# A change to a kernel

A Trainium2 kernel in raw Bass. Each change is traced through the code before it is run; then its result is given, and at the end why.

## The inputs

From the reference program:

~~~python
kernel_name = 'mk_decoder_postln_d1_seqx_r4_02fa18'
~~~

The reference program's inputs, by name, type and shape:

~~~text
x: float32 [32, 256, 256]
ctx_1024: float32 [32, 77, 256]
L0_attn_qkv_w: float32 [48, 256]
L0_attn_qkv_b: float32 [48]
L0_attn_proj_w: float32 [256, 256]
L0_attn_proj_b: float32 [256]
L0_ffn_bn_gamma: float32 [256]
L0_ffn_bn_beta: float32 [256]
L0_ffn_w_q: float32 [2048, 256]
L0_ffn_keys_p: float32 [8, 64, 2, 128]
L0_ffn_down: float32 [16384, 256]
L0_ffn_up: float32 [16384, 256]
~~~

## The kernel

This version passes the check below. Parts that the changes do not touch are left out, as marked.

~~~python
from contextlib import ExitStack
import concourse.bass as bass
from concourse import mybir
F32 = mybir.dt.float32
I32 = mybir.dt.int32
U32 = mybir.dt.uint32
ALU = mybir.AluOpType
ACT = mybir.ActivationFunctionType
AX = mybir.AxisListType
P = 128
BIG = 1e30
TINY = 1e-30
EPS = 1e-5
def decoder_layer(nc, x, xT, ctx_rows_d, ctx_cols_d, wqkvT_d, bqkv_d, projT_d, projb_d, gamma_d, beta_d, wq_d,
                  keysT_d, table_d, out_d):
    NB, S2, C = ctx_rows_d.shape
    T = x.shape[0] // NB
    NT = T // P
    CC = C // P
    HS = wqkvT_d.shape[1] // 3
    NHEAD = C // HS
    TILES = x.shape[0] // P
    KD, NPH, NK = keysT_d.shape
    NH = NPH // 2
    K = 8
    NE, W2 = table_d.shape
    NG = 4
    RG = (S2 + NG - 1) // NG
    RP = NG * RG
    W = T + 1
    assert NB == P // NG and C == T == 2 * P and W2 == 2 * C and NK == 64 and KD == P and NH == 8
    ctx = ExitStack()
    with ctx:
        def sb(name, shape, dt=F32):
            return ctx.enter_context(nc.sbuf_tensor(name, shape, dt))
        def sem(name):
            return ctx.enter_context(nc.semaphore(name))
        x1_d = nc.dram_tensor("x1_scratch", (x.shape[0], C), F32, kind="Internal").ap()
        x2_d = nc.dram_tensor("x2_scratch", (x.shape[0], C), F32, kind="Internal").ap()
        dist_d = nc.dram_tensor("dist_scratch", (NB, RP * T), F32, kind="Internal").ap()
        bank = [ctx.enter_context(nc.psum_tensor(f"bank{i}", [P, 512], F32)) for i in range(8)]
        ident = sb("ident", [P, P])
        iota_i = sb("iota_i", [P, T], I32)
        iota = sb("iota", [P, T])
        iota8 = sb("iota8", [P, K])
        causal = sb("causal", [P, NT, P])
        ones = sb("ones", [P, RP])
        fold = sb("fold", [P, NB])
        GAP = 32
        wqkv = sb("wqkv", [P, CC, 2 * GAP + HS])
        bias = sb("bias", [2 * GAP + HS, 1])
        proj = sb("proj", [P, C])
        gamma = sb("gamma", [P, CC])
        beta = sb("beta", [P, CC])
        keymap = sb("keymap", [P, CC, NPH * NK])
        bn = sb("bn", [P, CC, NB, 6])
        bn_mv = sb("bn_mv", [P, CC, 2])
        bn_scale = sb("bn_scale", [P, CC])
        bn_shift = sb("bn_shift", [P, CC])
        bn_tmp = sb("bn_tmp", [P, CC])
        eps_col = sb("eps_col", [P, 1])
# ... lines 62 to 116 left out
        pool_rests, dve_rests, act_rests = sem("pool_rests"), sem("dve_rests"), sem("act_rests")
# ... lines 118 to 126 left out
        x2T_ready = sem("x2T_ready")
        score_mm = sem("score_mm")
        scores_read = sem("scores_read")
        sel_ready = sem("sel_ready")
        place_ready = sem("place_ready")
        gate_ready = sem("gate_ready")
        valsT_mm = sem("valsT_mm")
        valsT_ready = sem("valsT_ready")
        hot_ready = sem("hot_ready")
        gated_ready = sem("gated_ready")
        a_mm = sem("a_mm")
        coef_ready = sem("coef_ready")
        h_mm = sem("h_mm")
        gel_ready = sem("gel_ready")
        out_mm = sem("out_mm")
        sum3_done = sem("sum3_done")
        var3_ready = sem("var3_ready")
        std3_ready = sem("std3_ready")
        y_ready = sem("y_ready")
        y_out = [sem(f"y_out{i}") for i in range(2)]
        early = ctx.enter_context(ExitStack())
        ctx_rows = early.enter_context(nc.sbuf_tensor("ctx_rows", [S2, NB, C], F32))
        ctx_norm = early.enter_context(nc.sbuf_tensor("ctx_norm", [RP, NB], F32))
        def rest(eng, spare):
            eng.sem_inc(spare, 1)
        def later(b, n):
            return not (isinstance(b, int) and b < n)
        def pipeline(eng, stages, peel, unroll=2, total=NB):
            def step(i, par):
                for stage, lag in stages:
                    if lag is None:
                        stage()
                        continue
                    b = i - lag
                    if not isinstance(b, int) or 0 <= b < total:
                        stage(b, (par + lag) % 2)
# ... lines 163 to 169 left out
        def dmas(b, par):
            return 8 * (b - par) + 16
        with ExitStack() as st:
            def sa(name, shape, dt=F32):
                return st.enter_context(nc.sbuf_tensor(name, shape, dt))
# ... lines 175 to 207 left out
            def _(sp):
                def one(ap, b):
                    return ap[bass.ds(b, 1)].rearrange("a p t c -> (a p) t c")
# ... lines 211 to 226 left out
                def load_x(b, par):
                    if later(b, 2):
                        sp.wait_ge(sum_done, b - 1)
                    sp.dma_start(x_sb[:, par], one(xb, b)).then_inc(x_in[par], 16)
                def store_x1(b, par):
                    sp.wait_ge(x1_ready, b + 1)
                    sp.dma_start(one(x1b, b), x1_sb[:, par]).then_inc(x1_out[par], 16)
                def store_dist(b, par):
                    sp.wait_ge(root_ready, b + 1)
                    sp.dma_start(dist_d[bass.ds(b, 1)].rearrange("a (i j) -> (a i) j", i=RP),
                                 dist_sb[:, par]).then_inc(dist_out[par], 16)
                for part in range(3):
                    of = slice(HS * part, HS * (part + 1))
                    at = slice(GAP * part, GAP * part + HS)
                    sp.dma_start(wqkv[:, :, at], wqkvT_d[:, of].rearrange("(k p) d -> p k d", k=CC)).then_inc(w_in, 16)
                    sp.dma_start(bias[at, :], bqkv_d[of]).then_inc(w_in, 16)
                pipeline(sp, [(load_xT, 0), (load_x, 5), (store_x1, 7), (store_dist, 10)], 12)
                for par in range(2):
# ... lines 245 to 270 left out
                def squares(b, par):
                    pool.wait_ge(x1T_ready, b + 1)
                    pool.tensor_tensor(x1sq[:, :, :], x1T[:, par], x1T[:, par], ALU.mult)
                    pool.drain()
                    if later(b, 2):
                        pool.wait_ge(dist_mm, b - 1)
                    pool.tensor_tensor(x1sum[:, par, :], x1sq[:, 0, :], x1sq[:, 1, :], ALU.add).then_inc(sq_ready, 1)
                    pool.drain()
                pipeline(pool, [(squares, 0)], 2)
            @block.tensor
            def _(pe):
                def qkv(b, par):
                    pe.wait_ge(xT_in[par], dmas(b, par))
                    if later(b, 1):
                        pe.wait_ge(vT_ready, b)
                    for c in range(CC):
                        mm = pe.matmul(ps_qkv, wqkv[:, c, :], xT_sb[:, par, c, :], start=(c == 0), stop=(c == CC - 1))
                    mm.then_inc(qkv_mm, 1)
                def turn_v(b, par):
                    pe.wait_ge(vT_ready, b + 1)
                    if later(b, 1):
                        pe.wait_ge(v_ready, b)
                    for t in range(NT):
                        mm = pe.transpose(ps_v[:, t, :], vT[:, par, t * P:(t + 1) * P], ident[:, :])
                    mm.then_inc(v_mm, 1)
                def wei(b, par):
                    pe.wait_ge(qk_ready, b + 1)
                    if later(b, 1):
                        pe.wait_ge(weio_ready, b)
                    pe.matmul(ps_wei[:, 0, :], kT[:, par, P:T], qT[:, par, P:T], start=True, stop=True)
                    pe.matmul(ps_wei[:, 1:3, :].rearrange("p k t -> p (k t)"), kT[:, par, 0:P], qT[:, par, :],
                              start=True, stop=True).then_inc(wei_mm, 1)
                def head(b, par):
                    pe.wait_ge(v_ready, b + 1)
                    pe.wait_ge(weid_ready, b + 1)
                    pe.wait_ge(weio_ready, b + 1)
                    if later(b, 1):
                        pe.wait_ge(head_ready, b)
                    pe.matmul(ps_head, v_sb[:, par, 0, :], weiT[:, par, 1:3, :].rearrange("p k t -> p (k t)"),
                              start=True, stop=False)
                    pe.matmul(ps_head[:, P:T], v_sb[:, par, 1, :], weiT[:, par, 0, :], start=False, stop=True)\
                        .then_inc(head_mm, 1)
                def attn(b, par):
                    pe.wait_ge(head_ready, b + 1)
                    if not later(b, 1):
                        pe.wait_ge(setup_v, 1)
                    if later(b, 1):
                        pe.wait_ge(sum_done, b)
                    for t in range(NT):
                        mm = pe.matmul(ps_attn[:, t, :], headT[:, par, t * P:(t + 1) * P], proj[:, :],
                                       start=True, stop=True)
                    mm.then_inc(attn_mm, 1)
                def turn_x1(b, par):
                    pe.wait_ge(x1_ready, b + 1)
                    if later(b, 1):
                        pe.wait_ge(x1T_ready, b)
                    for c in range(CC):
                        for t in range(NT):
                            mm = pe.transpose(ps_x1T[:, c, t * P:(t + 1) * P], x1_sb[:, par, t, c * P:(c + 1) * P],
                                              ident[:, :])
                    mm.then_inc(x1T_mm, 1)
                def dist(b, par):
                    pe.wait_ge(ctxm2_ready, b + 1)
                    pe.wait_ge(x1T_ready, b + 1)
                    if later(b, 1):
                        pe.wait_ge(dist_ready, b)
                    for c in range(CC):
                        pe.matmul(ps_dist, ctxm2[:, par, c, :], x1T[:, par, c, :], start=(c == 0), stop=False)
                    pe.wait_ge(sq_ready, b + 1)
                    pe.matmul(ps_dist, ones[:, :], x1sum[:, par, :], start=False, stop=True).then_inc(dist_mm, 1)
# ... lines 341 to 356 left out
                def wei_off(b, par):
                    act.wait_ge(weid_ready, b + 1)
                    act.wait_ge(wei_mm, b + 1)
                    if later(b, 2):
                        act.wait_ge(head_mm, b - 1)
                    act.activation(weiT[:, par, 2, :], ps_wei[:, 2, :], ACT.Copy).then_inc(weio_ready, 1)
                def x1_cols(b, par):
                    act.wait_ge(x1T_mm, b + 1)
                    if later(b, 2):
                        act.wait_ge(dist_mm, b - 1)
                        act.wait_ge(sq_ready, b - 1)
                    act.activation(x1T[:, par], ps_x1T[:, :, :], ACT.Copy).then_inc(x1T_ready, 1)
                def ctx_scale(b, par):
                    if not later(b, 1):
                        for part in ctx_in:
                            act.wait_ge(part, 32)
                    if later(b, 2):
                        act.wait_ge(dist_mm, b - 1)
                    rest(act, act_rests)
                    act.activation(ctxm2[:, par, :, 0:S2],
                                   ctx_cols[:, :, bass.ds(b, 1), :].rearrange("p k a s -> p k (a s)"),
                                   ACT.Copy, scale=-2.0).then_inc(ctxm2_ready, 1)
                def head(b, par):
                    act.wait_ge(head_mm, b + 1)
                    if later(b, 2):
                        act.wait_ge(attn_mm, b - 1)
                    act.activation(headT[0:HS, par, :], ps_head[0:HS], ACT.Copy).then_inc(head_ready, 1)
                def std(b, par):
                    act.wait_ge(var_ready, b + 1)
                    act.activation(sd1[:, par, :], mv1[:, par, :, 1], ACT.Sqrt, bias=eps_col[:, :])\
                        .then_inc(std_ready, 1)
                def root(b, par):
                    act.wait_ge(dist_ready, b + 1)
                    act.activation(dist_sb[:, par, :], dist_sb[:, par, :], ACT.Sqrt).then_inc(root_ready, 1)
# ... lines 391 to 395 left out
                def v(b, par):
                    dve.wait_ge(v_mm, b + 1)
                    if later(b, 2):
                        dve.wait_ge(head_mm, b - 1)
                    dve.tensor_copy(v_sb[:, par, :, 0:HS], ps_v[:, :, 0:HS]).then_inc(v_ready, 1)
                def wei_diag(b, par):
                    dve.wait_ge(wei_mm, b + 1)
                    if later(b, 2):
                        dve.wait_ge(head_mm, b - 1)
                    dve.tensor_tensor(weiT[:, par, 0:2, :], ps_wei[:, 0:2, :], causal[:, :, :], ALU.mult)\
                        .then_inc(weid_ready, 1)
                def dist(b, par):
                    dve.wait_ge(dist_mm, b + 1)
                    if later(b, 2):
                        dve.wait_ge(dist_out[par], dmas(b, par) - 16)
                    dve.tensor_scalar(dist_sb[:, par, :], ps_dist, ctx_norm[:, bass.ds(b, 1)], TINY, ALU.add, ALU.max)\
                        .then_inc(dist_ready, 1)
                def residual(b, par):
                    dve.wait_ge(attn_mm, b + 1)
                    dve.wait_ge(x_in[par], dmas(b, par))
                    dve.tensor_tensor(y1[:, par], ps_attn, x_sb[:, par], ALU.add).then_inc(sum_done, 1)
                def recip(b, par):
                    dve.wait_ge(std_ready, b + 1)
                    dve.reciprocal(rs1[:, par, :], sd1[:, par, :])
                def settle():
                    dve.drain()
                def stats(b, par):
                    for t in range(NT):
                        dve.bn_stats(out=st1[:, par, t, :], in_=y1[:, par, t, :])
                def aggr(b, par):
                    for t in range(NT):
                        last = dve.bn_aggr(out=mv1[:, par, t, :], in_=st1[:, par, t, :])
                    last.then_inc(var_ready, 1)
                def scale(b, par):
                    if later(b, 2):
                        dve.wait_ge(x1_out[par], dmas(b, par) - 16)
                        dve.wait_ge(x1T_mm, b - 1)
                    for t in range(NT):
                        last = dve.tensor_scalar(x1_sb[:, par, t, :], y1[:, par, t, :], mv1[:, par, t, 0:1],
                                                 rs1[:, par, t:t + 1], ALU.subtract, ALU.mult)
                    last.then_inc(x1_ready, 1)
                def norms(b, par):
                    if isinstance(b, int) and b < NB // 8:
                        dve.wait_ge(ctx_in[b], 32)
                        for k in range(8 * b, 8 * b + 8):
                            dve.tensor_tensor_reduce(out=sq_scr[:, k % 8, :], in0=ctx_rows[:, k, :],
                                                     in1=ctx_rows[:, k, :], scale=1.0, scalar=0.0, op0=ALU.mult,
                                                     op1=ALU.add, accum_out=ctx_norm[0:S2, k:k + 1])
                def setup(b, par):
                    if not later(b, 1):
                        dve.wait_ge(p_in, 64)
                        dve.tensor_reduce(proj[0:HS, :], projT[:, :].rearrange("d (c h) -> d c h", h=NHEAD), AX.X,
                                          ALU.add).then_inc(setup_v, 1)
                        dve.tensor_copy(iota[:, :], iota_i[:, :])
                        dve.tensor_copy(iota8[:, :], iota_i[:, 0:K])
                        dve.tensor_reduce(fold[:, :], ident[:, :].rearrange("p (g b) -> p b g", g=NG), AX.X, ALU.add)
# ... lines 452 to 454 left out
        with ExitStack() as st:
            def sw(name, shape, dt=F32):
                return st.enter_context(nc.sbuf_tensor(name, shape, dt))
# ... lines 458 to 493 left out
                def one(ap, b):
                    return ap[bass.ds(b, 1)].rearrange("a p t c -> (a p) t c")
                def load(b, par):
                    if later(b, 2):
                        sp.wait_ge(sum2_done, b - 1)
                    sp.dma_start(x1_sb[:, par], one(x1b, b)).then_inc(x1_in[par], 16)
                def store(b, par):
                    sp.wait_ge(x2_ready, b + 1)
                    sp.dma_start(one(x2b, b), x2_sb[:, par]).then_inc(x2_out[par], 16)
# ... lines 503 to 524 left out
            def _(act):
# ... lines 526 to 533 left out
                def ramps(b, par):
                    if later(b, 2):
                        act.wait_ge(mask_ready, b - 1)
                    rest(act, act_rests)
                    act.activation(ramp[:, par, :], iota[0:S2, :], ACT.Relu, scale=4.0,
                                   bias=bounds[0:S2, 0, bass.ds(b, 1)]).then_inc(ramp_ready, 1)
                def std(b, par):
                    act.wait_ge(var2_ready, b + 1)
                    act.activation(sd2[:, par, :], mv2[:, par, :, 1], ACT.Sqrt, bias=eps_col[:, :])\
                        .then_inc(std2_ready, 1)
                def norm(b, par):
                    act.wait_ge(shift2_ready, b + 1)
                    if later(b, 2):
                        act.wait_ge(x2_out[par], dmas(b, par) - 16)
                        act.wait_ge(x2T_mm, b - 1)
                    for t in range(NT):
                        last = act.activation(x2_sb[:, par, t, :], y2[:, par, t, :], ACT.Identity,
                                              scale=rs2[:, par, t:t + 1], bias=nb2[:, par, t:t + 1])
                    last.then_inc(x2_ready, 1)
                pipeline(act, [(norm, 4), (ramps, 0), (std, 3)], 6)
                act.wait_ge(bnvar_ready, 1)
                act.activation(bn_tmp[:, :], bn_mv[:, :, 1], ACT.Sqrt, bias=eps_col[:, :]).then_inc(bnstd_ready, 1)
            @block.tensor
            def _(pe):
                pe.wait_ge(wq_in, 32)
                for c in range(CC):
                    for g in range(NPH):
                        mm = pe.matmul(ps_key[2 * c + g // NH][:, (g % NH) * NK:(g % NH + 1) * NK],
                                       wq_rows[:, g, c * P:(c + 1) * P], keysT[:, g, :], start=True, stop=True)
                mm.then_inc(keymap_mm, 1)
                pe.wait_ge(path_done, 1)
                for a in range(2):
                    mm = pe.matmul(ps_bounds[:, a, :], lo_hi[:, a, :], fold[:, :], start=True, stop=True)
                mm.then_inc(bounds_mm, 1)
                def warp(b, par):
                    pe.wait_ge(mask_ready, b + 1)
                    if later(b, 2):
                        pe.wait_ge(sum2_done, b - 1)
                    for t in range(NT):
                        mm = pe.matmul(ps_warp[par][:, t, :], mask[:, par, t * P:(t + 1) * P],
                                       ctx_rows[:, bass.ds(b, 1), :].rearrange("s a c -> s (a c)"),
                                       start=True, stop=True)
                    mm.then_inc(warp_mm, 1)
                def turn(b, par):
                    pe.wait_ge(x2_ready, b + 1)
                    if later(b, 2):
                        pe.wait_ge(bn_done, b - 1)
                    for c in range(CC):
                        for t in range(NT):
                            mm = pe.transpose(ps_x2T[par][:, c, t * P:(t + 1) * P],
                                              x2_sb[:, par, t, c * P:(c + 1) * P], ident[:, :])
                    mm.then_inc(x2T_mm, 1)
                pe.wait_ge(keymap_done, 1)
                pipeline(pe, [(turn, 4), (warp, 1)], 6)
            @block.vector
            def _(dve):
                dve.wait_ge(table_init, 1)
                for g in range(NG):
# ... lines 592 to 597 left out
                    def row(w, t):
                        dve.tensor_tensor(best[q, bass.ds(t, T)], acc[q, bass.ds(w + 1, T)], acc[q, bass.ds(w, T)],
                                          ALU.min)
                        dve.drain()
                        dve.tensor_tensor_scan(acc[q, bass.ds(w + W + 1, T)], best[q, bass.ds(t, T)],
                                               cost[q, bass.ds(t, T)], BIG, ALU.min, ALU.add)
                        dve.drain()
                    U = 10
# ... lines 606 to 629 left out
                def climb(q, r, t, par):
                    dve.scalar_tensor_tensor(out=picked[q, par, :], in0=iota[q, :], scalar=path[q, bass.ds(r + 1, 1)],
                                             in1=best[q, bass.ds(t, T)], op0=ALU.is_le, op1=ALU.mult,
                                             accum_out=path[q, bass.ds(r, 1)])
                    dve.drain()
                for g in range(NG - 1, -1, -1):
# ... lines 636 to 641 left out
                    U = 10
# ... lines 643 to 657 left out
                def masks(b, par):
                    dve.wait_ge(ramp_ready, b + 1)
                    if later(b, 2):
                        dve.wait_ge(warp_mm, b - 1)
                    dve.scalar_tensor_tensor(out=mask[:, par, :], in0=iota[0:S2, :],
                                             scalar=bounds[0:S2, 1, bass.ds(b, 1)], in1=ramp[:, par, :],
                                             op0=ALU.is_le, op1=ALU.min).then_inc(mask_ready, 1)
                def add(b, par):
                    dve.wait_ge(warp_mm, b + 1)
                    dve.wait_ge(x1_in[par], dmas(b, par))
                    if later(b, 2):
                        dve.wait_ge(x2_ready, b - 1)
                    dve.tensor_tensor(y2[:, par], ps_warp[par], x1_sb[:, par], ALU.add).then_inc(sum2_done, 1)
                def stats(b, par):
                    for t in range(NT):
                        dve.bn_stats(out=st2[:, par, t, :], in_=y2[:, par, t, :])
                def aggr(b, par):
                    for t in range(NT):
                        last = dve.bn_aggr(out=mv2[:, par, t, :], in_=st2[:, par, t, :])
                    last.then_inc(var2_ready, 1)
                def recip(b, par):
                    dve.wait_ge(std2_ready, b + 1)
                    dve.reciprocal(rs2[:, par, :], sd2[:, par, :])
                def shift(b, par):
                    dve.scalar_tensor_tensor(out=nb2[:, par, :], in0=mv2[:, par, :, 0], scalar=-1.0,
                                             in1=rs2[:, par, :], op0=ALU.mult, op1=ALU.mult)\
                        .then_inc(shift2_ready, 1)
                def chan_stats(b, par):
                    dve.wait_ge(x2T_mm, b + 1)
                    for c in range(CC):
                        last = dve.bn_stats(out=bn[:, c, bass.ds(b, 1), :].rearrange("p a s -> p (a s)"),
                                            in_=ps_x2T[par][:, c, :])
                    last.then_inc(bn_done, 1)
                def settle():
                    dve.drain()
# ... lines 693 to 695 left out
                for c in range(CC):
                    last = dve.bn_aggr(out=bn_mv[:, c, :], in_=bn[:, c, :, :].rearrange("p b s -> p (b s)"))
                last.then_inc(bnvar_ready, 1)
                dve.wait_ge(bnstd_ready, 1)
                dve.reciprocal(bn_scale[:, :], bn_tmp[:, :])
# ... lines 701 to 706 left out
        early.close()
        with ExitStack() as st:
            def se(name, shape, dt=F32):
                return st.enter_context(nc.sbuf_tensor(name, shape, dt))
            HK = NH * K
            GROUPS = TILES // 2
            NQ = 16
            TQ = P // NQ
            CL = 32
            BUFS = 4
            dnT = se("dnT", [P, CC, CL, P])
            up = se("up", [P, CL, C])
            gelh = se("gelh", [P, 2, CL, 2, P])
            hot_hi = se("hot_hi", [P, BUFS, TQ, P])
            hot_lo = se("hot_lo", [P, BUFS, TQ, 2 * CL])
            offs = se("offs", [P, 2 * CL])
            x2_res = se("x2_res", [P, 2, 2, C])
            x2T = se("x2T", [P, CC, 2, P])
            xnT = se("xnT", [P, CC, 2, P])
            top = se("top", [P, 2, NH, K])
            top_i = se("top_i", [P, 2, NH, K], U32)
            pair = se("pair", [P, NH, K, K])
            sel = se("sel", [P, NH, K])
            sel_i = se("sel_i", [P, NH, K], U32)
# ... lines 731 to 752 left out
            rows_d = table_d[0:P * CL].rearrange("(e c) w -> e c w", c=CL)
            def groups(eng, step):
                for g in range(2):
                    step(g, g)
                with eng.Fori(1, GROUPS // 2 - 1) as j:
                    for par in range(2):
                        step(2 * j + par, par)
                for g in range(GROUPS - 2, GROUPS):
                    step(g, g % 2)
            def within(g, n):
                return not isinstance(g, int) or g + n < GROUPS
            block = st.enter_context(nc.Block())
            @block.sync
            def _(sp):
                def one(ap, g):
                    return ap[bass.ds(g, 1)].rearrange("g p a c -> (g p) a c")
                def store(g, par):
                    sp.wait_ge(y_ready, g + 1)
                    sp.dma_start(one(outg, g), yo[:, par]).then_inc(y_out[par], 16)
                def load_res(g, par):
                    if later(g, 2):
                        sp.wait_ge(sum3_done, g - 1)
                    sp.dma_start(x2_res[:, par], one(x2g, g)).then_inc(res_in[par], 16)
                def load_tile(g, par):
                    sp.wait_ge(xT_mm, g - 1)
                    sp.dma_start(x2_tile[:, par], one(x2g, g)).then_inc(x2_in[par], 16)
# ... lines 779 to 783 left out
                def step(g, par):
                    if within(g, 2):
                        load_tile(g + 2, par)
                    if later(g, 1):
                        store(g - 1, 1 - par)
                    if within(g, 1):
                        load_res(g + 1, 1 - par)
                groups(sp, step)
                store(GROUPS - 1, 1)
                for par in range(2):
                    sp.wait_ge(y_out[par], 16 * GROUPS // 2)
            @block.gpsimd
            def _(pool):
                def gated(g, par, q):
                    pool.wait_ge(hot_ready, g * NQ + (q + 1))
                    rest(pool, pool_rests)
                    pool.tensor_tensor(hot_lo[:, q % BUFS], hot_lo[:, q % BUFS],
                                       valsT[:, par, 2, TQ * q:TQ * (q + 1), None].to_broadcast([P, TQ, 2 * CL]),
                                       ALU.mult).then_inc(gated_ready, 1)
                def step(g, par):
                    for q in range(NQ):
                        gated(g, par, q)
                groups(pool, step)
            @block.tensor
            def _(pe):
                def turn(g, par):
                    pe.wait_ge(x2_in[par], 8 * (g - par) + 16)
                    if later(g, 1):
                        pe.wait_ge(valsT_ready, g)
                        pe.wait_ge(x2T_ready, g)
                        pe.wait_ge(xn_ready, g)
                    for k in range(CC):
                        for a in range(2):
                            mm = pe.transpose(ps_xT[:, k, a, :], x2_tile[:, par, a, k * P:(k + 1) * P], ident[:, :])
                    mm.then_inc(xT_mm, 1)
                def score(g, a):
                    pe.wait_ge(xn_ready, g + 1)
                    if later(g, 1) or a:
                        pe.wait_ge(scores_read, 2 * g + a)
                    for p in range(2):
                        for k in range(CC):
                            mm = pe.matmul(ps_score[p][:, :], xnT[:, k, a, :], keymap[:, k, p * NH * NK:(p + 1) * NH * NK],
                                           start=(k == 0), stop=(k == CC - 1))
                    mm.then_inc(score_mm, 1)
                def turn_vals(g):
                    pe.wait_ge(place_ready, 2 * (g + 1))
                    pe.wait_ge(gate_ready, 2 * (g + 1))
                    pe.wait_ge(x2T_ready, g + 1)
                    pe.wait_ge(xn_ready, g + 1)
                    for v in range(3):
                        mm = pe.transpose(ps_vals[:, v, :], vals[:, v, :, :].rearrange("p a n -> p (a n)"), ident[:, :])
                    mm.then_inc(valsT_mm, 1)
                def hidden(g, q):
                    pe.wait_ge(x2T_ready, g + 1)
                    if later(g, 1) or q >= 2:
                        pe.wait_ge(gel_ready, g * NQ + (q - 1))
                    for c in range(2):
                        for k in range(CC):
                            for half in range(2):
                                rows = slice(half * P // 2, (half + 1) * P // 2)
                                mm = pe.matmul(ps_h[q % 2][rows, c, :], dnT[:, k, 2 * q + c, rows],
                                               x2T[:, k, :, :].rearrange("p a t -> p (a t)"),
                                               start=(k == 0), stop=(k == CC - 1))
                    mm.then_inc(h_mm, 1)
                def coefs(g, q):
                    pe.wait_ge(gated_ready, g * NQ + (q + 1))
                    if later(g, 1) or q >= 2:
                        pe.wait_ge(coef_ready, g * NQ + (q - 1))
                    for t in range(TQ):
                        for half in range(2):
                            rows = slice(half * P // 2, (half + 1) * P // 2)
                            mm = pe.matmul(ps_a[q % 2][rows, t * 2 * CL:(t + 1) * 2 * CL], hot_hi[:, q % BUFS, t, rows],
                                           hot_lo[:, q % BUFS, t, :], start=True, stop=True)
                    mm.then_inc(a_mm, 1)
                def output(g, par, a, some):
                    if some[0] == 0:
                        pe.wait_ge(coef_ready, NQ * (g + 1))
                        if a == 0 and later(g, 1):
                            pe.wait_ge(sum3_done, g)
                    for c in some:
                        mm = pe.matmul(ps_out[:, a, :], gelh[:, par, c, a, :], up[:, c, :],
                                       start=(c == 0), stop=(c == CL - 1))
                    if some[-1] == CL - 1:
                        mm.then_inc(out_mm, 1)
                turn(0, 0)
                score(0, 0)
                for q in range(NQ):
# ... lines 871 to 874 left out
                    for k in range(CC):
                        for c in range(2):
                            mm = pe.transpose(ps_dn[q % 4][:, k, c, :], dn[:, 2 * q + c, k * P:(k + 1) * P], ident[:, :])
                    mm.then_inc(dnT_mm, 1)
                pe.wait_ge(dnT_ready, NQ)
                score(0, 1)
                for q in range(NQ):
# ... lines 882 to 887 left out
                def step(g, par):
                    for q in range(NQ):
                        coefs(g, q)
                        if q == 10 and within(g, 1):
                            turn_vals(g + 1)
                        if q == NQ - 1 and within(g, 2):
                            turn(g + 2, par)
                        if within(g, 1):
                            hidden(g + 1, q)
                    if within(g, 2):
                        score(g + 2, 0)
                    output(g, par, 0, range(0, CL // 2))
                    if within(g, 2):
                        score(g + 2, 1)
                    output(g, par, 0, range(CL // 2, CL))
                    output(g, par, 1, range(0, CL))
                groups(pe, step)
            @block.scalar
            def _(act):
                def norm_in(g):
                    act.wait_ge(xT_mm, g + 1)
                    if later(g, 1):
                        act.wait_ge(score_mm, 2 * g)
                    rest(act, act_rests)
                    for k in range(CC):
                        last = act.activation(xnT[:, k, :, :], ps_xT[:, k, :, :], ACT.Identity,
                                              scale=bn_scale[:, k:k + 1], bias=bn_shift[:, k:k + 1])
                    last.then_inc(xn_ready, 1)
                def raw_in(g):
                    if later(g, 1):
                        act.wait_ge(h_mm, NQ * g)
                    rest(act, act_rests)
                    act.activation(x2T[:, :, :, :], ps_xT[:, :, :, :], ACT.Copy).then_inc(x2T_ready, 1)
                def gates(g, a):
                    act.wait_ge(sel_ready, 2 * g + (a + 1))
                    if later(g, 1):
                        act.wait_ge(valsT_mm, g)
                    rest(act, act_rests)
                    act.activation(vals[:, 2, a, :], sel[:, :, :].rearrange("p h k -> p (h k)"), ACT.Sigmoid)\
                        .then_inc(gate_ready, 1)
                def vals_cols(g, par):
                    act.wait_ge(valsT_mm, g + 1)
                    rest(act, act_rests)
                    act.activation(valsT[:, par], ps_vals[:, :, :], ACT.Copy).then_inc(valsT_ready, 1)
                def gelu(g, par, q):
                    act.wait_ge(h_mm, g * NQ + (q + 1))
                    rest(act, act_rests)
                    act.activation(gelh[:, par, 2 * q:2 * q + 2, :, :].rearrange("p c a t -> p c (a t)"), ps_h[q % 2],
                                   ACT.Gelu).then_inc(gel_ready, 1)
                def std(g):
                    act.wait_ge(var3_ready, g + 1)
                    rest(act, act_rests)
                    act.activation(sd3[:, :], mv3[:, :, 1], ACT.Sqrt, bias=eps_col[:, :]).then_inc(std3_ready, 1)
                act.wait_ge(norm_ready, 1)
                norm_in(0)
                raw_in(0)
                for q in range(NQ):
                    act.wait_ge(dnT_mm, q + 1)
                    act.activation(dnT[:, :, 2 * q:2 * q + 2, :], ps_dn[q % 4], ACT.Copy).then_inc(dnT_ready, 1)
                gates(0, 0)
                for q in range(NQ):
                    gelu(0, 0, q)
                gates(0, 1)
                vals_cols(0, 0)
                norm_in(1)
                raw_in(1)
                gates(1, 0)
                gates(1, 1)
                def step(g, par):
                    for q in range(NQ):
                        if q == 11 and within(g, 1):
                            vals_cols(g + 1, 1 - par)
                        if q == NQ - 1 and within(g, 2):
                            norm_in(g + 2)
                        if within(g, 1):
                            gelu(g + 1, 1 - par, q)
                        if q == 3 and later(g, 1):
                            std(g - 1)
                    if within(g, 2):
                        raw_in(g + 2)
                        gates(g + 2, 0)
                        gates(g + 2, 1)
                groups(act, step)
                std(GROUPS - 1)
            @block.vector
            def _(dve):
                def route(g, a):
                    dve.wait_ge(score_mm, 2 * g + (a + 1))
                    rest(dve, dve_rests)
                    for p in range(2):
                        for h in range(NH):
                            dve.max(out=top[:, p, h, :], in_=ps_score[p][:, h * NK:(h + 1) * NK])
                    dve.drain()
                    for p in range(2):
                        for h in range(NH):
                            last = dve.max_index(out=top_i[:, p, h, :], in_max=top[:, p, h, :],
                                                 in_values=ps_score[p][:, h * NK:(h + 1) * NK])
                    last.then_inc(scores_read, 1)
                    dve.tensor_tensor(pair[:, :], top[:, 0, :, :, None].to_broadcast([P, NH, K, K]),
                                      top[:, 1, :, None, :].to_broadcast([P, NH, K, K]), ALU.add)
                    dve.drain()
                    if later(g, 1) or a:
                        dve.wait_ge(gate_ready, 2 * g + a)
                        rest(dve, dve_rests)
                    for h in range(NH):
                        last = dve.max(out=sel[:, h, :], in_=pair[:, h, :, :].rearrange("p a b -> p (a b)"))
                    last.then_inc(sel_ready, 1)
                    dve.drain()
                    for h in range(NH):
                        dve.max_index(out=sel_i[:, h, :], in_max=sel[:, h, :],
                                      in_values=pair[:, h, :, :].rearrange("p a b -> p (a b)"))
                    dve.drain()
                    flat_i = sel_i[:, :, :].rearrange("p h k -> p (h k)")
                    dve.tensor_scalar(half_i[:, 0, :], flat_i, 3, None, ALU.logical_shift_right)
                    dve.tensor_scalar(half_i[:, 1, :], flat_i, K - 1, None, ALU.bitwise_and)
                    dve.drain()
                    for p in range(2):
                        dve.tensor_tensor(pick[:, p], half_i[:, p, :, None].to_broadcast([P, HK, K]),
                                          iota8[:, None, :].to_broadcast([P, HK, K]), ALU.is_equal)
                    dve.drain()
                    for p in range(2):
                        by_head = pick[:, p].rearrange("p (h k) j -> p h k j", h=NH)
                        dve.tensor_tensor(by_head, by_head, top_i[:, p, :, None, :].to_broadcast([P, NH, K, K]), ALU.mult)
                    dve.drain()
                    for p in range(2):
                        dve.tensor_reduce(half_key[:, p, :], pick[:, p], AX.X, ALU.add)
                    dve.drain()
                    dve.tensor_scalar(upper[:, :], half_key[:, 1, :], float(CL), None, ALU.is_ge)
                    dve.drain()
                    if later(g, 1):
                        dve.wait_ge(valsT_mm, g)
                        rest(dve, dve_rests)
                    dve.scalar_tensor_tensor(out=vals[:, 0, a, :], in0=half_key[:, 0, :], scalar=2.0, in1=upper[:, :],
                                             op0=ALU.mult, op1=ALU.add)
                    dve.scalar_tensor_tensor(out=vals[:, 1, a, :], in0=upper[:, :], scalar=-float(CL),
                                             in1=half_key[:, 1, :], op0=ALU.mult, op1=ALU.add).then_inc(place_ready, 1)
                def hots(g, par, q):
                    if q == 0:
                        dve.wait_ge(valsT_ready, g + 1)
                    if later(g, 1) or q >= BUFS:
                        dve.wait_ge(a_mm, g * NQ + (q + 1 - BUFS))
                    rest(dve, dve_rests)
                    some = slice(TQ * q, TQ * (q + 1))
                    dve.tensor_tensor(hot_hi[:, q % BUFS], iota[:, None, 0:P].to_broadcast([P, TQ, P]),
                                      valsT[:, par, 0, some, None].to_broadcast([P, TQ, P]), ALU.is_equal)
                    dve.tensor_tensor(hot_lo[:, q % BUFS], offs[:, None, :].to_broadcast([P, TQ, 2 * CL]),
                                      valsT[:, par, 1, some, None].to_broadcast([P, TQ, 2 * CL]), ALU.is_equal)\
                        .then_inc(hot_ready, 1)
                def coefs(g, par, q):
                    if q == 0:
                        dve.wait_ge(gel_ready, NQ * (g + 1))
                    dve.wait_ge(a_mm, g * NQ + (q + 1))
                    rest(dve, dve_rests)
                    some = gelh[:, par, :, :, TQ * q:TQ * (q + 1)]
                    dve.tensor_tensor(some, ps_a[q % 2][:, :].rearrange("p (t a c) -> p c a t", t=TQ, a=2), some, ALU.mult)\
                        .then_inc(coef_ready, 1)
                def norm(g, par):
                    dve.wait_ge(out_mm, 2 * (g + 1))
                    dve.wait_ge(res_in[par], 8 * (g - par) + 16)
                    dve.tensor_tensor(y3[:, :, :], ps_out[:, :, :], x2_res[:, par], ALU.add).then_inc(sum3_done, 1)
                    dve.drain()
                    for a in range(2):
                        dve.bn_stats(out=st3[:, a, :], in_=y3[:, a, :])
                    dve.drain()
                    for a in range(2):
                        last = dve.bn_aggr(out=mv3[:, a, :], in_=st3[:, a, :])
                    last.then_inc(var3_ready, 1)
                def scale(g, par):
                    dve.wait_ge(std3_ready, g + 1)
                    dve.reciprocal(rs3[:, :], sd3[:, :])
                    dve.drain()
                    if later(g, 2):
                        dve.wait_ge(y_out[par], 8 * (g - par))
                    for a in range(2):
                        last = dve.tensor_scalar(yo[:, par, a, :], y3[:, a, :], mv3[:, a, 0:1], rs3[:, a:a + 1],
                                                 ALU.subtract, ALU.mult)
                    last.then_inc(y_ready, 1)
                dve.tensor_copy(offs[0:64, :], iota[0:64, 0:2 * CL])
                dve.tensor_scalar(offs[64:P, :], iota[64:P, 0:2 * CL], -float(CL), None, ALU.add)
                dve.drain()
                route(0, 0)
                route(0, 1)
                AHEAD = 3
                for q in range(AHEAD):
                    hots(0, 0, q)
                route(1, 0)
                route(1, 1)
                def step(g, par):
                    for q in range(NQ):
                        if q + AHEAD < NQ:
                            hots(g, par, q + AHEAD)
                        elif within(g, 1):
                            hots(g + 1, 1 - par, q + AHEAD - NQ)
                        coefs(g, par, q)
                        if q == 0 and later(g, 1):
                            norm(g - 1, 1 - par)
                        if q == 6 and later(g, 1):
                            scale(g - 1, 1 - par)
                    if within(g, 2):
                        route(g + 2, 0)
                        route(g + 2, 1)
                groups(dve, step)
                norm(GROUPS - 1, 1)
                scale(GROUPS - 1, 1)
def kernel(x, ctx_1024, L0_attn_qkv_w, L0_attn_qkv_b, L0_attn_proj_w, L0_attn_proj_b, L0_ffn_bn_gamma,
           L0_ffn_bn_beta, L0_ffn_w_q, L0_ffn_keys_p, L0_ffn_down, L0_ffn_up):
    import numpy as np
    import concourse.bacc as bacc
    from concourse import mybir
    from concourse.bass_utils import run_bass_kernel_spmd as run
    B, T, C = x.shape
# ... lines 1099 to 1120 left out
    for name, v in ins.items():
        arrays[f"in_{name}"] = v
        args.append(nc.dram_tensor(f"in_{name}", v.shape, mybir.dt.from_np(v.dtype), kind="ExternalInput").ap())
    args.append(nc.dram_tensor("out_y", (B * T, C), mybir.dt.float32, kind="ExternalOutput").ap())
# ... lines 1125 to 1128 left out
~~~

## The check

Each version is built for the chip and then run in the instruction-level simulator with its race detector on. The run must end, and the outputs must be finite and agree with the reference within bounds. A version can fail by a data race, a semaphore race, a deadlock, NaN or inf, wrong values, a read of memory that it has not written, or a refusal by the build. The simulator fills memory that was never written with NaN and refuses most reads of bytes that still belong to an earlier tile.

## Change 1, to the kernel above

~~~diff
--- before.py
+++ after.py
@@ -40,16 +40,11 @@
         dist_d = nc.dram_tensor("dist_scratch", (NB, RP * T), F32, kind="Internal").ap()
         bank = [ctx.enter_context(nc.psum_tensor(f"bank{i}", [P, 512], F32)) for i in range(8)]
         ident = sb("ident", [P, P])
-        iota_i = sb("iota_i", [P, T], I32)
         iota = sb("iota", [P, T])
         iota8 = sb("iota8", [P, K])
-        causal = sb("causal", [P, NT, P])
         ones = sb("ones", [P, RP])
         fold = sb("fold", [P, NB])
         GAP = 32
-        wqkv = sb("wqkv", [P, CC, 2 * GAP + HS])
-        bias = sb("bias", [2 * GAP + HS, 1])
-        proj = sb("proj", [P, C])
         gamma = sb("gamma", [P, CC])
         beta = sb("beta", [P, CC])
         keymap = sb("keymap", [P, CC, NPH * NK])
@@ -133,7 +128,8 @@
         valsT_mm = sem("valsT_mm")
         valsT_ready = sem("valsT_ready")
         hot_ready = sem("hot_ready")
-        gated_ready = sem("gated_ready")
+        gated_pool = sem("gated_pool")
+        gated_act = sem("gated_act")
         a_mm = sem("a_mm")
         coef_ready = sem("coef_ready")
         h_mm = sem("h_mm")
@@ -147,6 +143,11 @@
         early = ctx.enter_context(ExitStack())
         ctx_rows = early.enter_context(nc.sbuf_tensor("ctx_rows", [S2, NB, C], F32))
         ctx_norm = early.enter_context(nc.sbuf_tensor("ctx_norm", [RP, NB], F32))
+        iota_i = early.enter_context(nc.sbuf_tensor("iota_i", [P, T], I32))
+        causal = early.enter_context(nc.sbuf_tensor("causal", [P, NT, P], F32))
+        wqkv = early.enter_context(nc.sbuf_tensor("wqkv", [P, CC, 2 * GAP + HS], F32))
+        bias = early.enter_context(nc.sbuf_tensor("bias", [2 * GAP + HS, 1], F32))
+        proj = early.enter_context(nc.sbuf_tensor("proj", [P, C], F32))
         def rest(eng, spare):
             eng.sem_inc(spare, 1)
         def later(b, n):
@@ -713,7 +714,8 @@
             NQ = 16
             TQ = P // NQ
             CL = 32
-            BUFS = 4
+            BUFS = 6
+            AHEAD = 5
             dnT = se("dnT", [P, CC, CL, P])
             up = se("up", [P, CL, C])
             gelh = se("gelh", [P, 2, CL, 2, P])
@@ -799,9 +801,9 @@
                     rest(pool, pool_rests)
                     pool.tensor_tensor(hot_lo[:, q % BUFS], hot_lo[:, q % BUFS],
                                        valsT[:, par, 2, TQ * q:TQ * (q + 1), None].to_broadcast([P, TQ, 2 * CL]),
-                                       ALU.mult).then_inc(gated_ready, 1)
+                                       ALU.mult).then_inc(gated_pool, 1)
                 def step(g, par):
-                    for q in range(NQ):
+                    for q in range(0, NQ, 2):
                         gated(g, par, q)
                 groups(pool, step)
             @block.tensor
@@ -846,7 +848,7 @@
                                                start=(k == 0), stop=(k == CC - 1))
                     mm.then_inc(h_mm, 1)
                 def coefs(g, q):
-                    pe.wait_ge(gated_ready, g * NQ + (q + 1))
+                    pe.wait_ge(gated_act if q % 2 else gated_pool, g * (NQ // 2) + (q // 2 + 1))
                     if later(g, 1) or q >= 2:
                         pe.wait_ge(coef_ready, g * NQ + (q - 1))
                     for t in range(TQ):
@@ -934,6 +936,14 @@
                     rest(act, act_rests)
                     act.activation(gelh[:, par, 2 * q:2 * q + 2, :, :].rearrange("p c a t -> p c (a t)"), ps_h[q % 2],
                                    ACT.Gelu).then_inc(gel_ready, 1)
+                def gated(g, par, q):
+                    act.wait_ge(hot_ready, g * NQ + (q + 1))
+                    rest(act, act_rests)
+                    for t in range(TQ):
+                        at = TQ * q + t
+                        last = act.activation(hot_lo[:, q % BUFS, t, :], hot_lo[:, q % BUFS, t, :], ACT.Identity,
+                                              scale=valsT[:, par, 2, at:at + 1])
+                    last.then_inc(gated_act, 1)
                 def std(g):
                     act.wait_ge(var3_ready, g + 1)
                     rest(act, act_rests)
@@ -953,6 +963,8 @@
                 raw_in(1)
                 gates(1, 0)
                 gates(1, 1)
+                gated(0, 0, 1)
+                gated(0, 0, 3)
                 def step(g, par):
                     for q in range(NQ):
                         if q == 11 and within(g, 1):
@@ -961,10 +973,16 @@
                             norm_in(g + 2)
                         if within(g, 1):
                             gelu(g + 1, 1 - par, q)
-                        if q == 3 and later(g, 1):
-                            std(g - 1)
+                        if q % 2:
+                            if q + 4 < NQ:
+                                gated(g, par, q + 4)
+                            elif within(g, 1):
+                                gated(g + 1, 1 - par, q + 4 - NQ)
                     if within(g, 2):
                         raw_in(g + 2)
+                    if later(g, 1):
+                        std(g - 1)
+                    if within(g, 2):
                         gates(g + 2, 0)
                         gates(g + 2, 1)
                 groups(act, step)
@@ -1067,7 +1085,6 @@
                 dve.drain()
                 route(0, 0)
                 route(0, 1)
-                AHEAD = 3
                 for q in range(AHEAD):
                     hots(0, 0, q)
                 route(1, 0)
@@ -1081,10 +1098,11 @@
                         coefs(g, par, q)
                         if q == 0 and later(g, 1):
                             norm(g - 1, 1 - par)
-                        if q == 6 and later(g, 1):
-                            scale(g - 1, 1 - par)
                     if within(g, 2):
                         route(g + 2, 0)
+                    if later(g, 1):
+                        scale(g - 1, 1 - par)
+                    if within(g, 2):
                         route(g + 2, 1)
                 groups(dve, step)
                 norm(GROUPS - 1, 1)
~~~

### Trace

1. The diff, hunk by hunk.
   - `iota_i`, `causal`, `wqkv`, `bias` and `proj` leave the persistent stack for `early`, which closes before the third phase.
   - Semaphore `gated_ready` is split into `gated_pool` and `gated_act`.
   - `BUFS` goes 4 -> 6 (third dimension of the rings `hot_hi`, `hot_lo`), and `AHEAD` goes 3 -> 5.
   - Pool gates only even q. PE waits on one of two semaphores. ACT gains `gated` for odd q, in place on `hot_lo`.
   - ACT issues `gated(0, 0, 1)` and `gated(0, 0, 3)` before the loop and q + 4 inside it. `std` moves after `raw_in`.
   - DVE `scale(g - 1)` moves from q == 6 to between the two routes.

2. Moved tensors. Do their readers end before `early.close()`? The printed readers are the first-phase matmuls, `wei_diag`, `attn`, and the copies `iota[:, :] <- iota_i` and `iota8 <- iota_i`. The third phase reads `iota`, `iota8` and `ident`, which stay persistent. No printed third-phase line names a moved tensor. Some first-phase lines are left out, so their uses are not judged.

3. Space in phase three. Freed: 1024 + 1024 + 2*(64+HS)*4 + 4 + 1024 bytes, near 3.8 KB with HS at most 32. Added: two slots of `hot_hi` at 8*128*4 = 4096 and two of `hot_lo` at 8*64*4 = 2048, so 12288. Net growth is about 8.4 KB. The large visible tensors are `dnT` 32768, `up` 32768, `gelh` 65536, `hot_hi` 24576 and `hot_lo` 12288. The declarations of `vals`, `valsT`, `pick`, `dn` and others are left out, so the total cannot be formed. A refusal stays possible but unproven.

4. Counts of the split semaphore. PE waits `g * (NQ // 2) + (q // 2 + 1)`. Pool visits 0, 2, ..., 14, so q = 0 gives 1, q = 8 gives 5 and q = 14 gives 8; for g = 1, q = 0 gives 9. ACT visits 1, 3 before the loop. Then trip q = 1 gives 5, q = 11 gives 15, q = 13 gives (g+1, 1) and q = 15 gives (g+1, 3). The order is ascending with 8 per group, and for odd q = 15 the value is 8. Each semaphore has one incrementing engine, and the counts match.

5. The ACT instruction. `activation(..., ACT.Identity, scale=valsT[:, par, 2, at:at + 1])` uses a [P, 1] scale, SBUF in and out, legal for ScalarE. Input and output are the same bytes for one t, and different t are disjoint. `valsT` for the group was written by ACT's own `vals_cols`; DVE waits `valsT_ready >= g + 1` before `hots`, and ACT waits on the `hot_ready` that follows. The chain orders the read after the write.

6. Does the new order deadlock? In trip g = 0, ACT q = 1 waits `hot_ready >= 6`, given by DVE at q = 0 through `hots(0, 0, 5)`, which has no `a_mm` wait. ACT q = 9 needs hot 14, issued at DVE q = 8 after `a_mm` passes 8. DVE at q = 11 calls `hots(1, 1, 0)` and needs `valsT_ready >= 2`, from ACT q = 11, itself needing `turn_vals(1)` at PE q = 10. PE q = 11 needs `gated_act >= 6`, which is q = 11, done at ACT q = 7. No cycle appears.

7. Moved `std` and `scale`. ACT runs `std(g-1)` before `gates(g+2, 0)`; `var3_ready` comes from DVE q = 0. DVE `route(g+2, 0)` waits for `gate_ready` 2(g+2), already given the step before. `scale` then waits for `std3_ready`, and `route(g+2, 1)` waits for gates after `std`. SP's `store(g-1)` blocks only later loads, and those are needed a step later. `y3` is next written by `norm(g)` in the next step, after `scale`. This closes.

8. Ring slots at 6. Within a group, `hots(g, par, q)` writes slot q % 6 and waits `a_mm >= g * NQ + (q + 1 - BUFS)`. For q = 6: slot 0, wait 1 on g = 0, which is the matmul of q = 0. For q = 15: slot 3, wait 10, matmul q = 9, also slot 3. Inside a group the guard is exact.

9. Does the guard hold across the group boundary? The slot index is q % 6 with q restarting at 0, while the wait counts g*16 + q. 16 % 4 was 0, so the old slots continued; 16 % 6 is 4, so the new ones do not. The last users in group 0 are slot 0: q = 12; slot 1: q = 13; slot 2: q = 14; slot 3: q = 15; slot 4: q = 10; slot 5: q = 11.
   `hots(1, 1, 0)` writes slot 0 and waits `a_mm >= 16 + 1 - 6 = 11`, the matmuls of q = 0..10. Slot 0 still holds q = 12, which needs `a_mm >= 13`.

10. Can another line order that pair? `hots(1, 1, 0)` is issued at DVE q = 11, before `coefs(0, 0, 11)`. The last DVE `a_mm` wait before it is 11, in `coefs(0, 0, 10)`. `valsT_ready >= 2` comes from ACT `vals_cols(1)`, after `turn_vals(1)` following PE q = 10; it says nothing of PE q = 12. PE `coefs(0, 12)` waits `gated_pool >= 7` and `coef_ready >= 11`, both obtainable without the DVE write. So the PE read of `hot_hi[:, 0]` and `hot_lo[:, 0]` and the DVE write of slot 0 have no order.
   The Pool read and write of `hot_lo[:, 0]` for q = 12 waits only `hot_ready >= 13`, and DVE waits for no gated semaphore, so that pair is unordered as well.

11. Next slots: `hots(1, 1, 1)` waits 12 and overwrites slot 1 of q = 13, which needs 14; `hots(1, 1, 2)` waits 13 against a needed 15. ACT's in-place gating of q = 13 is exposed in the same manner. The pattern repeats at every later group boundary.

12. Weighing. The unordered pair of step 10 exists on every schedule, at g = 0, q = 11, inside the race detector's view. Wrong values could follow, because q = 12 would multiply the next group's one-hot rows, but the race is met first. Space is an unproven alternative. The forecast is a data race on `hot_hi`/`hot_lo` slot 0.

Verdict before the run: it fails with a data race (chance of passing: 3 in 100).

### Result

The version failed with a data race.

~~~text
RaceCondition: Single-core race (core 0)
WRITE(hot_hi) without proper synchronization with prior op READ(hot_hi) which is PE instruction #1281, but this WRITE is only synchronized with PE instructions through #1256.
Prior Instruction I-4541 :  PE Matmult wait:S[coef_ready]>=11 out=[dt.float32@bank5_set:[[512, 64], [1, 64]]] in=[dt.float32@hot_lo_set:[[3072, 128], [1, 64]], dt.float32@hot_hi_set:[[6144, 128], [1, 64]]] start_tensor_calc=True stop_tensor_calc=True tile_size=(128, 64) tile_position=(0, 0) 
Current Instruction I-8840 : DVE TensorTensor out=[dt.float32@hot_hi_set:[[6144, 128], [1, 1024]]] in=[dt.float32@iota_set:[[256, 128], [0, 8], [1, 128]], dt.float32@valsT_set+384:[[768, 128], [1, 8], [0, 128]]] op=AluOpType.is_equal 
~~~

## Trying a fix

Steps 9 and 10 found this: the prior PE Matmult, waiting `coef_ready` >= 11, is q = 12 reading slot 0 of `hot_hi`; the DVE write, reading `valsT_set+384`, is `hots(1, 1, 0)`. The guard must count the slot's actual last user; six slots then remain.

~~~diff
--- before.py
+++ after.py
@@ -1044,5 +1044,6 @@
                         dve.wait_ge(valsT_ready, g + 1)
                     if later(g, 1) or q >= BUFS:
-                        dve.wait_ge(a_mm, g * NQ + (q + 1 - BUFS))
+                        user = q - BUFS if q >= BUFS else q + (NQ - 1 - q) // BUFS * BUFS - NQ
+                        dve.wait_ge(a_mm, g * NQ + (user + 1))
                     rest(dve, dve_rests)
                     some = slice(TQ * q, TQ * (q + 1))
~~~

For g = 1, q = 0 to 5 the waits become 13, 14, 15, 16, 11 and 12, each covering the slot's last matmul and therefore its gating. The risk is deadlock: at DVE q = 11 to 14 the PE must run one `coefs` further, but those need `coef_ready` 11 to 14, already given, and gates issued earlier. No space is added. A fault in left-out lines or later groups is the remaining risk. Chance of passing: 88 in 100.

The patched version failed with a data race.

~~~text
RaceCondition: Single-core race (core 0)
WRITE(y3) without proper synchronization with prior op READ(y3) which is DVE instruction #6578, but this WRITE is only synchronized with DVE instructions through #6577.
Prior Instruction I-10117 : DVE TensorScalarPtr wait:S[y_out1]>=224 out=[dt.float32@yo_set+512:[[1024, 128], [1, 256]]] in=[dt.float32@y3_set:[[512, 128], [1, 256]], dt.float32@mv3_set:[[4, 128], [1, 1]], dt.float32@rs3_set:[[2, 128], [1, 1]]] op0=AluOpType.subtract reverse0=False op1=AluOpType.mult reverse1=False apply_transpose=False is_tensor_scalar_addr=False is_scalar_tensor_tensor=False is_tensor_tensor_scan=False negate_second_output=False 
[cut]
~~~

### A second try, on top of the first

The ring race is gone; the first patch left a second fault it had hidden. The prior read of `y3` sits in `scale` with `y_out1` >= 224, that is 8 * (g - par), so g = 29, par = 1. The change moved that call from q == 6 to the end of step 30. There `within(30, 2)` is false, so no `route`, with its drains, follows. The next write of `y3` is `norm(30)` at q == 0 of step 31. Its `out_mm` wait reaches back only to `coefs(30, 1, 15)`, before `scale(29)`; the last drain on the way is the one inside `scale`. The message is cut before the writing instruction. `scale(30)` and the closing `norm(GROUPS - 1, 1)` repeat the slip. A drain ahead of the write in `norm` mends both and leaves `scale` where the change put it.

~~~diff
--- before.py
+++ after.py
@@ -1062,4 +1062,5 @@
                         .then_inc(coef_ready, 1)
                 def norm(g, par):
+                    dve.drain()
                     dve.wait_ge(out_mm, 2 * (g + 1))
                     dve.wait_ge(res_in[par], 8 * (g - par) + 16)
~~~

The drain at the head of `norm` completes both `tensor_scalar` reads of `y3` before the `tensor_tensor` overwrites it, in step 31 and in the closing call alike. A drain waits only for earlier DVE work, whose semaphore waits have already passed, so no deadlock arises and no count or space changes. The run had reached the last groups before stopping; the remaining risk is a fault in the closing lines or in values not yet compared. Chance of passing: 91 in 100.

The patched version passed the check.

The final pass confirms both orders, with no chip run. The first edit alone still failed on `y3`; the drain was not run without the first edit. The drain also stands where `route` already drains. For q = 0 to 3 after a boundary, reuse distance stays four, as with the four-slot ring. Corrections: "coefs(30, 1, 15)" has `par` 0; "one `coefs` further" is two beyond the old wait.

## Why change 1 failed

The deciding rule for the ring is the code's arithmetic: a guard that subtracts `BUFS` from a running count fits an index restarting each group only if `BUFS` divides `NQ`. With `BUFS = 4` it did, and q = 0 of group 1 waited for 16 - 3 = 13. The Trainium skill's overview makes unsynchronized access by independent engines a real hazard, so a chip could multiply the next group's one-hot rows (not run).

The second fault has another rule, shown by the second run: the check does not take DVE program order alone as order between a read and a later overwrite. Before the change, `scale(g - 1)` ran at q == 6, ahead of `coefs(g, par, 15)`. The `out_mm` wait in `norm(g)` reached that `coefs` through `coef_ready` and PE's `output(g)`, so it covered the reads of `y3`. Moved behind that `coefs`, `scale` depended on the drains of `route`, which the last two steps skip. Whether a chip, whose VectorE queue is strict FIFO, would overwrite `y3` before those reads is not shown.

The trace in hindsight. Steps 9 and 10 decided the first race.

Step 11 is false in "ACT's in-place gating of q = 13 is exposed in the same manner": ACT issues that gating at its q = 9, before `vals_cols(1)` at q = 11, and DVE waits for `valsT_ready >= 2` before reusing slot 1. The PE reads there remain exposed.

Step 7's "This closes" is false for the last two steps: it rested on `scale` coming first in DVE program order, and the second run reported a race on `y3`. The patched version adds the missing drain.

Step 1 calls `BUFS` the third dimension of the rings; in `[P, BUFS, TQ, P]` it is the second, which changes nothing in the verdict.

Step 3 rested on left-out declarations; the runs show the build accepted the space. Step 2 also left unseen lines unjudged.

To carry over. When a ring's depth changes and its index restarts each group while the free-slot wait counts across groups, check that the depth divides the group length or that the wait covers each slot's actual last user, and compute the first reuse after a group boundary by hand. When a call moves later, check in the last trips too which wait or drain still orders its reads before the next overwrite.
